# Two conditioned attention layers with rotary, masked softmax and residual projections

A Trainium2 kernel in raw Bass, and a series of changes to it. Each change is traced through the code, then its result is given.

The kernel runs a setup block and then, for each of two layers, the blocks `project`, `attend` and `finish`, with every engine written as its own stream and ordered by semaphores. In `attend`, four batches of four head groups form steps `s = b * NG + g`. For each step the tensor engine makes scores, multiplies probabilities by `v_aug` into `ACC`, and transposes the result through `TURN`; the scalar engine takes exponentials and copies `ACC` to `oT`, and the vector engine finds row maxima and writes `O`. `TURN` also carries the negated row maxima, which the scalar engine copies to `shift_rows[g]` and a DMA on the sync queue moves into `q_aug[g]`. Row maxima run two steps ahead of the scores (`LEAD = 2`), and each reuse of a PSUM bank or buffer is held by a count.

## The inputs

The reference program's inputs, by name, type and shape:

~~~text
x: float32 [4, 512, 256]
cond_2048: float32 [4, 512]
mask_BxS_ff1: float32 [4, 512]
L0_cond_pos: float32 [512, 1, 32]
L0_cond_rms_w: float32 [256]
L0_cond_w_cond: float32 [512, 512]
L0_cond_w_qkv: float32 [256, 768]
L0_cond_w_out: float32 [256, 256]
L1_cond_norm_w: float32 [256]
L1_cond_norm_b: float32 [256]
L1_cond_q_w: float32 [256, 256]
L1_cond_q_b: float32 [256]
L1_cond_k_w: float32 [256, 256]
L1_cond_k_b: float32 [256]
L1_cond_v_w: float32 [256, 256]
L1_cond_v_b: float32 [256]
L1_cond_emb_w: float32 [512, 512]
L1_cond_emb_b: float32 [512]
L1_cond_sb_norm_w: float32 [256]
L1_cond_sb_norm_b: float32 [256]
L1_cond_out_w: float32 [256, 256]
L1_cond_out_b: float32 [256]
~~~

## The kernel

This version passes the check below.

~~~python
from contextlib import ExitStack
import concourse.bass as bass
from concourse import mybir
F32 = mybir.dt.float32
F16 = mybir.dt.float16
ALU = mybir.AluOpType
ACT = mybir.ActivationFunctionType
AX = mybir.AxisListType
P = 128
B, S, C, H = 4, 512, 256, 16
DH = C // H
TPB = S // P
NT = B * TPB
CT = C // P
COND = 2 * C
KC = COND // P
G = 4
NG = H // G
W32 = 32
QT = TPB
KT = TPB
PAIRS = 2
EXPS = KT * PAIRS
MAXES = G * QT
HIGH_LOW = [(0, 0), (0, 1), (1, 0), (1, 1)]
ROW_MASK = 4 * DH
ROW_SHIFT = 96
MASK_UNIT = 64.0
MASK_VALUE = 1e6
RMS_W, NORM_W, NORM_B, Q_B, K_B, SBN_W, SBN_B, EMB_B, MASK = 0, 2, 4, 6, 8, 10, 12, 14, 18
VEC_ROWS = MASK + NT
def build(nc, x, cond, mask, pos, rms_w, w_cond, w_qkv, w_out, norm_w, norm_b, q_w, q_b, k_w, k_b,
          v_w, v_b, emb_w, emb_b, sbn_w, sbn_b, out_w, out_b, out):
    with ExitStack() as ctx:
        def sb(name, shape, dt=F32):
            return ctx.enter_context(nc.sbuf_tensor(name, shape, dt))
        def sem(name):
            return ctx.enter_context(nc.semaphore(name))
        bank = [ctx.enter_context(nc.psum_tensor(f"bank{i}", [P, 512], F32)) for i in range(4, 8)]
        score_bank = [ctx.enter_context(nc.psum_tensor(f"score{i}", [P, 2, 512], F32)) for i in range(2)]
        bank = [score_bank[0][:, 0, :], score_bank[0][:, 1, :], score_bank[1][:, 0, :],
                score_bank[1][:, 1, :]] + [t[:, :] for t in bank]
        MAX_BANKS, ACC, TURN = (4, 5), bank[6], bank[7]
        X = sb("X", [P, NT, C])
        V = sb("V", [P, NT, C])
        O = sb("O", [P, NT, C])
        XN = O
        xT = [sb(f"xT{i}", [P, CT, 512]) for i in range(2)]
        parts = [sb(f"parts{i}", [P, 2, 2 * CT, 512], F16) for i in range(2)]
        q_aug = [sb(f"q_aug{g}", [P, G, 512], F16) for g in range(NG)]
        k_aug = [sb(f"k_aug{g}", [P, G, 512], F16) for g in range(NG)]
        v_aug = [sb(f"v_aug{g}", [P, KT, G, W32]) for g in range(NG)]
        probs = [sb(f"probs{i}", [P, G, 512]) for i in range(KT)]
        oT = sb("oT", [P, 512])
        row_max = [sb(f"row_max{i}", [P, MAXES]) for i in range(2)]
        neg_max = [sb(f"neg_max{i}", [P, MAXES], F16) for i in range(2)]
        shift_rows = [sb(f"shift_rows{g}", [MAXES, P], F16) for g in range(NG)]
        inv_sum = sb("inv_sum", [P, QT, G, 1])
        wqkv = sb("wqkv", [P, CT, 3 * C])
        wo = sb("wo", [P, CT, C])
        wc = sb("wc", [P, KC, COND])
        wqkv1 = sb("wqkv1", [P, CT, 3 * C])
        wo1 = sb("wo1", [P, CT, C])
        vb_row = sb("vb_row", [P, C])
        ob_row = sb("ob_row", [P, C])
        ident = sb("ident", [P, P])
        ident16 = sb("ident16", [P, P], F16)
        vec_rows = sb("vec_rows", [VEC_ROWS, P])
        vec = sb("vec", [P, VEC_ROWS])
        cond_rows = sb("cond_rows", [B, COND])
        condT = sb("condT", [P, KC, B])
        ss_rows = sb("ss_rows", [B, COND])
        mod0_scale = sb("mod0_scale", [P, CT, B])
        mod0_shift = sb("mod0_shift", [P, CT, B])
        mod1 = sb("mod1", [P, KC, B])
        mod1_scale = sb("mod1_scale", [P, CT, B])
        mod1_shift = sb("mod1_shift", [P, CT, B])
        mask_row = sb("mask_row", [B, S])
        mask_hi = sb("mask_hi", [B, S], F16)
        mask_lo = sb("mask_lo", [B, S], F16)
        stats = sb("stats", [P, NT, 6])
        moments = sb("moments", [P, NT, 2])
        spread = sb("spread", [P, NT])
        rstd = sb("rstd", [P, NT])
        pos_rows = sb("pos_rows", [P, TPB, 2 * DH])
        pos_wide = [sb(f"pos_wide{i}", [P, P // DH, DH]) for i in range(2)]
        sinT = sb("sinT", [P, S])
        cosT = sb("cosT", [P, S])
        rotate = sb("rotate", [P, P])
        plain, with_cos = ([probs[0][:, 2 * j + i, :] for i in range(2)] for j in range(2))
        roped = [probs[1][:, i, :] for i in range(2)]
        aug_fill = sb("aug_fill", [P, 2])
        v_tmp = [sb(f"v_tmp{i}", [P, C]) for i in range(2)]
        y_out = [sb(f"y_out{i}", [P, C]) for i in range(2)]
        qk_dram = nc.dram_tensor("qk_parts", [B, 2, 2, C, S], F16, kind="Internal").ap()
        mask_dram = nc.dram_tensor("mask_parts", [2, B, S], F16, kind="Internal").ap()
        setup(nc, ctx, locals())
        for layer in range(2):
            project(nc, layer, locals())
            attend(nc, layer, locals())
            finish(nc, layer, locals())
class View:
    def __init__(self, names):
        self.__dict__.update(names)
def sems(ctx, nc, tag, *names):
    return [ctx.enter_context(nc.semaphore(f"{tag}_{n}")) for n in names]
def setup(nc, ctx, names):
    m = View(names)
    with ExitStack() as own:
        (small_in, wc_in, wl_in, ew_in, ident_made, const_made, vec_turned, vec_ready, cond_turned,
         cond_ready, ss_made, ss_copied, ss_turned, mod_step, mask_step, mask_out, emb_free, pos_wide_made,
         pos_turned, pos_copied, aug_made) = sems(
            own, nc, "set", "small_in", "wc_in", "wl_in", "ew_in", "ident_made", "const_made",
            "vec_turned", "vec_ready", "cond_turned", "cond_ready", "ss_made", "ss_copied", "ss_turned",
            "mod_step", "mask_step", "mask_out", "emb_free", "pos_wide_made", "pos_turned", "pos_copied", "aug_made")
        rows = [(RMS_W, m.rms_w), (NORM_W, m.norm_w), (NORM_B, m.norm_b), (Q_B, m.q_b), (K_B, m.k_b),
                (SBN_W, m.sbn_w), (SBN_B, m.sbn_b), (EMB_B, m.emb_b)]
        x_in = sems(own, nc, "set", *[f"x_in{b}" for b in range(B)])
        block = own.enter_context(nc.Block())
        @block.sync
        def _(sp):
            sp.dma_start(m.cond_rows[:, :], m.cond).then_inc(small_in, 16)
            for at, v in rows:
                n = v.shape[0] // P
                sp.dma_start(m.vec_rows[at:at + n, :], v.rearrange("(a p) -> a p", p=P)).then_inc(small_in, 16)
            sp.dma_start(m.vec_rows[MASK:MASK + NT, :], m.mask.rearrange("b (t p) -> (b t) p", p=P))\
                .then_inc(small_in, 16)
            sp.dma_start(m.mask_row[:, :], m.mask).then_inc(small_in, 16)
            sp.dma_start(m.pos_rows[:, :, :], m.pos.rearrange("(t p) o d -> p t (o d)", p=P)).then_inc(small_in, 16)
            for b in range(B):
                sp.dma_start(m.X[:, b * TPB:(b + 1) * TPB, :], m.x[b].rearrange("(t p) c -> p t c", p=P))\
                    .then_inc(x_in[b], 16)
            sp.wait_ge(emb_free, 1)
            sp.dma_start(m.wc[:, :, :], m.emb_w.rearrange("(k p) n -> p k n", p=P)).then_inc(ew_in, 16)
            sp.wait_ge(mask_step, 3)
            sp.dma_start(m.mask_dram[0], m.mask_hi[:, :]).then_inc(mask_out, 16)
            sp.dma_start(m.mask_dram[1], m.mask_lo[:, :]).then_inc(mask_out, 16)
            sp.wait_ge(mask_out, 32)
            for b in range(B):
                sp.wait_ge(x_in[b], 16)
        @block.scalar
        def _(act):
            act.dma_start(m.wc[:, :, :], m.w_cond.rearrange("(k p) n -> p k n", p=P)).then_inc(wc_in, 16)
            act.dma_start(m.wqkv[:, :, :], m.w_qkv.rearrange("(k p) n -> p k n", p=P)).then_inc(wl_in, 16)
            act.dma_start(m.wo[:, :, :], m.w_out.rearrange("(k p) n -> p k n", p=P)).then_inc(wl_in, 16)
            for i, w in enumerate((m.q_w, m.k_w, m.v_w)):
                act.dma_start(m.wqkv1[:, :, i * C:(i + 1) * C], w.rearrange("(k p) n -> p k n", p=P))\
                    .then_inc(wl_in, 16)
            act.dma_start(m.wo1[:, :, :], m.out_w.rearrange("(k p) n -> p k n", p=P)).then_inc(wl_in, 16)
            act.dma_start(m.vb_row[:, :], m.v_b.partition_broadcast(P)).then_inc(wl_in, 16)
            act.dma_start(m.ob_row[:, :], m.out_b.partition_broadcast(P)).then_inc(wl_in, 16)
            act.wait_ge(cond_turned, 2)
            act.wait_ge(ss_made, 1)
            act.activation(m.condT[:, :, :], m.TURN[:, 0:KC * B].rearrange("p (k b) -> p k b", b=B), ACT.Silu)\
                .then_inc(cond_ready, 1)
            act.wait_ge(wl_in, 16 * 8)
        @block.gpsimd
        def _(pool):
            for n, (t, v) in enumerate([(m.ident, 0.0), (m.ident16, 0.0)]):
                pool.memset(t[:, :], v).then_inc(ident_made, 1)
            pool.wait_ge(ident_made, 2)
            for t in (m.ident, m.ident16):
                pool.affine_select(out=t[:, :], in_=t[:, :], compare_op=ALU.not_equal, fill=1.0, base=0,
                                   pattern=[[-1, P]], channel_multiplier=1).then_inc(ident_made, 1)
            pool.memset(m.rotate[:, :], 0.0).then_inc(ident_made, 1)
            pool.wait_ge(ident_made, 5)
            halves = m.rotate[:, :].rearrange("p (h two d) -> p h two d", two=2, d=DH // 2)
            for half, (base, value) in enumerate([(-DH // 2, -1.0), (0, 1.0)]):
                pool.affine_select(out=halves[:, :, half, :], in_=halves[:, :, half, :], compare_op=ALU.not_equal,
                                   fill=value, base=base, pattern=[[-DH, P // DH], [-1, DH // 2]],
                                   channel_multiplier=1).then_inc(ident_made, 1)
            pool.memset(m.aug_fill[:, :], 0.0).then_inc(const_made, 1)
            pool.memset(m.probs[0][:, 0:2, :], 0.0).then_inc(const_made, 1)
            rows_of = [(0, ROW_MASK, MASK_UNIT), (0, ROW_MASK + 1, MASK_UNIT), (1, ROW_SHIFT, 1.0)]
            for n, (col, row, value) in enumerate(rows_of):
                pool.wait_ge(const_made, 2 + n)
                at = m.aug_fill[:, col:col + 1]
                pool.affine_select(out=at, in_=at, compare_op=ALU.not_equal, fill=value, base=-row,
                                   pattern=[[0, 1]], channel_multiplier=1).then_inc(const_made, 1)
            n = 2 + len(rows_of)
            for g in range(NG):
                pool.memset(m.v_aug[g][:, :, :, DH:W32], 0.0).then_inc(const_made, 1)
            pool.wait_ge(const_made, n + NG)
            for g in range(NG):
                pool.memset(m.v_aug[g][:, :, :, DH:DH + 1], 1.0).then_inc(const_made, 1)
            n += 2 * NG
            pool.wait_ge(wl_in, 16 * 8)
            pool.tensor_scalar(m.wqkv[:, :, 0:C], m.wqkv[:, :, 0:C], float(DH) ** -0.5, None, ALU.mult)\
                .then_inc(const_made, 1)
            pool.wait_ge(const_made, n + 1)
        @block.tensor
        def _(pe):
            pe.wait_ge(ident_made, 4)
            pe.wait_ge(small_in, 16 * (len(rows) + 4))
            nc.tensor.transpose(m.bank[0][:, 0:VEC_ROWS], m.vec_rows[:, :], m.ident[0:VEC_ROWS, 0:VEC_ROWS])\
                .then_inc(vec_turned, 1)
            for layer in range(2):
                if layer:
                    for t in range(TPB):
                        pe.wait_ge(pos_wide_made, 2 * (t + 1))
                        for i in range(2):
                            last = nc.tensor.transpose(m.bank[4 + i][:, t * P:(t + 1) * P],
                                                       m.pos_wide[i][:, :, :].rearrange("p h d -> p (h d)"),
                                                       m.ident[:, :])
                        last.then_inc(pos_turned, 1)
                    pe.wait_ge(cond_ready, 1)
                for k in range(KC):
                    last = nc.tensor.transpose(m.TURN[:, k * B:(k + 1) * B], m.cond_rows[:, k * P:(k + 1) * P],
                                               m.ident[0:B, 0:B])
                last.then_inc(cond_turned, 1)
                pe.wait_ge(cond_ready, 1 + layer)
                pe.wait_ge(ew_in if layer else wc_in, 16)
                if layer:
                    pe.wait_ge(ss_copied, 1)
                for k in range(KC):
                    last = nc.tensor.matmul(m.ACC[0:B, :], m.condT[:, k, :], m.wc[:, k, :],
                                            start=(k == 0), stop=(k == KC - 1))
                last.then_inc(ss_made, 1)
                pe.wait_ge(ss_copied, 1 + layer)
                for k in range(KC):
                    last = nc.tensor.transpose(m.bank[1 + layer][:, k * B:(k + 1) * B],
                                               m.ss_rows[:, k * P:(k + 1) * P], m.ident[0:B, 0:B])
                last.then_inc(ss_turned, 1)
        @block.vector
        def _(dve):
            dve.wait_ge(vec_turned, 1)
            dve.tensor_copy(m.vec[:, :], m.bank[0][:, 0:VEC_ROWS]).then_inc(vec_ready, 1)
            dve.wait_ge(const_made, 2 + 3)
            zeros = m.probs[0][:, 0:2, :].bitcast(F16).rearrange("p a (b n) -> p (a b) n", b=2)
            for g in range(NG):
                for i, aug in enumerate((m.q_aug, m.k_aug)):
                    dve.tensor_scalar(aug[g][:, :, :], zeros, m.aug_fill[:, i:i + 1], None, ALU.add)\
                       .then_inc(aug_made, 1)
            dve.wait_ge(aug_made, 2 * NG)
            dve.wait_ge(small_in, 16 * (len(rows) + 4))
            dve.tensor_scalar(m.mask_row[:, :], m.mask_row[:, :], -1.0, MASK_VALUE / MASK_UNIT, ALU.add, ALU.mult)\
                .then_inc(mask_step, 1)
            dve.wait_ge(mask_step, 1)
            dve.tensor_copy(m.mask_hi[:, :], m.mask_row[:, :]).then_inc(mask_step, 1)
            dve.wait_ge(mask_step, 2)
            dve.tensor_tensor(m.mask_lo[:, :], m.mask_row[:, :], m.mask_hi[:, :], ALU.subtract).then_inc(mask_step, 1)
            dve.wait_ge(cond_turned, 1)
            dve.tensor_copy(m.condT[:, :, :], m.TURN[:, 0:KC * B].rearrange("p (k b) -> p k b", b=B))\
                .then_inc(cond_ready, 1)
            dve.wait_ge(ss_made, 1)
            dve.tensor_copy(m.ss_rows[:, :], m.ACC[0:B, :]).then_inc(ss_copied, 1)
            dve.wait_ge(ss_copied, 1)
            dve.tensor_copy(spare_cell(m), m.vec[:, 0:1]).then_inc(emb_free, 1)
            dve.wait_ge(ss_turned, 1)
            dve.wait_ge(vec_ready, 1)
            ss = m.bank[1][:, 0:KC * B].rearrange("p (k b) -> p k b", b=B)
            for h in range(CT):
                dve.tensor_scalar(m.mod0_scale[:, h, :], ss[:, h, :], 1.0, m.vec[:, RMS_W + h:RMS_W + h + 1],
                                  ALU.add, ALU.mult).then_inc(mod_step, 1)
            dve.tensor_copy(m.mod0_shift[:, :, :], ss[:, CT:2 * CT, :]).then_inc(mod_step, 1)
            for t in range(TPB):
                if t:
                    dve.wait_ge(pos_turned, t)
                for i in range(2):
                    both = m.pos_rows[:, t, :].rearrange("p (d two) -> p two d", two=2)
                    dve.tensor_copy(m.pos_wide[i][:, :, :], both[:, i:i + 1, :].broadcast_to([P, P // DH, DH]))\
                       .then_inc(pos_wide_made, 1)
            for t in range(NT):
                if t % TPB == 0:
                    dve.wait_ge(x_in[t // TPB], 16)
                dve.bn_stats(m.stats[:, t, :], m.X[:, t, :]).then_inc(mod_step, 1)
            dve.wait_ge(mod_step, 3 + NT)
            for t in range(NT):
                dve.bn_aggr(m.moments[:, t, :], m.stats[:, t, :]).then_inc(mod_step, 1)
            done = 3 + 2 * NT
            dve.wait_ge(ss_made, 2)
            dve.tensor_copy(m.ss_rows[:, :], m.ACC[0:B, :]).then_inc(ss_copied, 1)
            dve.wait_ge(ss_turned, 2)
            es = m.bank[2][:, 0:KC * B].rearrange("p (k b) -> p k b", b=B)
            for k in range(KC):
                dve.tensor_scalar(m.mod1[:, k, :], es[:, k, :], m.vec[:, EMB_B + k:EMB_B + k + 1],
                                  1.0 if k < CT else 0.0, ALU.add, ALU.add).then_inc(mod_step, 1)
            dve.wait_ge(mod_step, done + KC)
            for h in range(CT):
                dve.tensor_scalar(m.mod1_scale[:, h, :], m.mod1[:, h, :], m.vec[:, SBN_W + h:SBN_W + h + 1], None,
                                  ALU.mult).then_inc(mod_step, 1)
                dve.scalar_tensor_tensor(m.mod1_shift[:, h, :], m.mod1[:, h, :],
                                         m.vec[:, SBN_B + h:SBN_B + h + 1], m.mod1[:, CT + h, :],
                                         ALU.mult, ALU.add).then_inc(mod_step, 1)
            dve.wait_ge(pos_turned, TPB)
            dve.tensor_copy(m.sinT[:, :], m.bank[4]).then_inc(pos_copied, 1)
            dve.tensor_copy(m.cosT[:, :], m.bank[5]).then_inc(pos_copied, 1)
            dve.wait_ge(pos_copied, 2)
            dve.wait_ge(mod_step, done + KC + 2 * CT)
def spare_cell(m):
    return m.spread[:, 0:1]
def normalise(dve, act, m, step, root, centred):
    if dve is not None:
        if centred:
            dve.tensor_scalar(m.spread[:, :], m.moments[:, :, 1], 1e-5, None, ALU.add).then_inc(step, 1)
        else:
            dve.tensor_tensor(m.rstd[:, :], m.moments[:, :, 0], m.moments[:, :, 0], ALU.mult).then_inc(step, 1)
            dve.wait_ge(step, 1)
            dve.scalar_tensor_tensor(m.spread[:, :], m.moments[:, :, 1], 1e-6, m.rstd[:, :],
                                     ALU.add, ALU.add).then_inc(step, 1)
        n = 1 if centred else 2
        dve.wait_ge(root, 1)
        dve.reciprocal(m.rstd[:, :], m.spread[:, :]).then_inc(step, 1)
        n += 1
        dve.wait_ge(step, n)
    if act is not None:
        act.wait_ge(step, 1 if centred else 2)
        act.activation(m.spread[:, :], m.spread[:, :], ACT.Sqrt).then_inc(root, 1)
def normal_tile(dve, m, src, t, centred):
    if centred:
        return dve.tensor_scalar(m.XN[:, t, :], src[:, t, :], m.moments[:, t, 0:1], m.rstd[:, t:t + 1],
                                 ALU.subtract, ALU.mult)
    return dve.tensor_scalar(m.XN[:, t, :], src[:, t, :], m.rstd[:, t:t + 1], None, ALU.mult)
def project(nc, layer, names):
    m = View(names)
    w = m.wqkv1 if layer else m.wqkv
    with ExitStack() as own:
        (step, root, xn_ready, x_turned, xT_ready, qk_made, plain_ready, rotated, sin_done, cos_done, rope_done,
         high_made, low_made, v_made, v_read, v_ready) = sems(
            own, nc, f"pr{layer}", "step", "root", "xn_ready", "x_turned", "xT_ready", "qk_made", "plain_ready",
            "rotated", "sin_done", "cos_done", "rope_done", "high_made", "low_made", "v_made", "v_read",
            "v_ready")
        parts_out = sems(own, nc, f"pr{layer}", *[f"parts_out{i}" for i in range(4 * CT)])
        block = own.enter_context(nc.Block())
        NQ = 2 * CT
        QK_BANKS, V_BANKS, ROT_BANKS = (2, 3), (4, 5), (6, 7)
        def part(n, hl):
            return m.parts[n // NQ % 2][:, hl, n % NQ, :]
        def bias(n):
            at = (Q_B if n % NQ < CT else K_B) + n % CT
            return m.vec[:, at:at + 1]
        def parts_free(engine, n):
            if n >= 2 * NQ:
                engine.wait_ge(parts_out[n % (2 * NQ)], 16 * (n // (2 * NQ)))
        @block.vector
        def _(dve):
            normalise(dve, None, m, step, root, bool(layer))
            for t in range(NT):
                normal_tile(dve, m, m.X, t, bool(layer)).then_inc(xn_ready, 1)
            def rope(n):
                f = m.roped[n % 2][:, :]
                dve.wait_ge(rotated, n + 1)
                if n >= 2:
                    dve.wait_ge(high_made, n - 1)
                    dve.wait_ge(low_made, n - 1)
                dve.tensor_tensor(f, m.bank[ROT_BANKS[n % 2]], m.sinT[:, :], ALU.mult).then_inc(sin_done, 1)
                dve.wait_ge(sin_done, n + 1)
                dve.wait_ge(cos_done, n + 1)
                dve.tensor_tensor(f, f, m.with_cos[n % 2][:, :], ALU.add).then_inc(rope_done, 1)
            def low(n):
                dve.wait_ge(high_made, n + 1)
                parts_free(dve, n)
                if layer:
                    ins = dve.scalar_tensor_tensor(part(n, 1), m.bank[QK_BANKS[n % 2]], bias(n), part(n, 0),
                                                   ALU.add, ALU.subtract)
                else:
                    ins = dve.tensor_tensor(part(n, 1), m.roped[n % 2][:, :], part(n, 0), ALU.subtract)
                ins.then_inc(low_made, 1)
            def v_bias(n):
                dve.wait_ge(v_made, n + 1)
                if n >= 2:
                    dve.wait_ge(v_ready, n - 1)
                dve.tensor_tensor(m.v_tmp[n % 2][:, :], m.bank[V_BANKS[n % 2]][:, 0:C], m.vb_row[:, :],
                                  ALU.add).then_inc(v_read, 1)
            for n in range(NQ * B):
                if layer:
                    low(n)
                    if n % NQ == NQ - 1:
                        for t in range(TPB):
                            v_bias(n // NQ * TPB + t)
                else:
                    rope(n)
                    if n:
                        low(n - 1)
            if not layer:
                low(NQ * B - 1)
        @block.scalar
        def _(act):
            normalise(None, act, m, step, root, bool(layer))
            def turn(b):
                for h in range(CT):
                    act.wait_ge(x_turned, CT * b + h + 1)
                    if b >= 2:
                        act.wait_ge(v_made, TPB * (b - 1))
                    if layer:
                        scale, shift = m.vec[:, NORM_W + h:NORM_W + h + 1], m.vec[:, NORM_B + h:NORM_B + h + 1]
                    else:
                        scale, shift = m.mod0_scale[:, h, b:b + 1], m.mod0_shift[:, h, b:b + 1]
                    act.activation(m.xT[b % 2][:, h, :], m.bank[h], ACT.Identity, bias=shift, scale=scale)\
                        .then_inc(xT_ready, 1)
            def plain(n):
                act.wait_ge(qk_made, n + 1)
                if n >= 2:
                    act.wait_ge(rotated, n - 1)
                    act.wait_ge(cos_done, n - 1)
                act.activation(m.plain[n % 2][:, :], m.bank[QK_BANKS[n % 2]], ACT.Copy).then_inc(plain_ready, 1)
            def high(n):
                parts_free(act, n)
                if layer:
                    act.wait_ge(qk_made, n + 1)
                    ins = act.activation(part(n, 0), m.bank[QK_BANKS[n % 2]], ACT.Identity, bias=bias(n))
                else:
                    act.wait_ge(rope_done, n + 1)
                    ins = act.activation(part(n, 0), m.roped[n % 2][:, :], ACT.Copy)
                ins.then_inc(high_made, 1)
            turn(0)
            for n in range(NQ * B):
                b = n // NQ
                if layer:
                    high(n)
                else:
                    plain(n)
                    if n:
                        high(n - 1)
                if n % NQ == NQ - 1:
                    if b + 1 < B:
                        turn(b + 1)
                    if not layer:
                        for t in range(TPB * b, TPB * (b + 1)):
                            act.wait_ge(v_made, t + 1)
                            act.activation(m.V[:, t, :], m.bank[V_BANKS[t % 2]][:, 0:C], ACT.Copy).then_inc(v_read, 1)
            if not layer:
                high(NQ * B - 1)
        @block.gpsimd
        def _(pool):
            if layer:
                for n in range(NT):
                    pool.wait_ge(v_read, n + 1)
                    pool.tensor_scalar(m.V[:, n, :], m.v_tmp[n % 2][:, :], m.vec[:, MASK + n:MASK + n + 1], None,
                                       ALU.mult).then_inc(v_ready, 1)
            else:
                for n in range(NQ * B):
                    pool.wait_ge(plain_ready, n + 1)
                    if n >= 2:
                        pool.wait_ge(rope_done, n - 1)
                    pool.tensor_tensor(m.with_cos[n % 2][:, :], m.plain[n % 2][:, :], m.cosT[:, :], ALU.mult)\
                        .then_inc(cos_done, 1)
        @block.tensor
        def _(pe):
            def turn(b):
                for h in range(CT):
                    if b:
                        pe.wait_ge(xT_ready, CT * (b - 1) + h + 1)
                    for t in range(TPB):
                        pe.wait_ge(xn_ready, TPB * b + t + 1)
                        last = nc.tensor.transpose(m.bank[h][:, t * P:(t + 1) * P],
                                                   m.XN[:, TPB * b + t, h * P:(h + 1) * P], m.ident[:, :])
                    last.then_inc(x_turned, 1)
            def queries_keys(n):
                if n >= 2:
                    pe.wait_ge(low_made if layer else plain_ready, n - 1)
                i = n % NQ
                for k in range(CT):
                    last = nc.tensor.matmul(m.bank[QK_BANKS[n % 2]], w[:, k, i * P:(i + 1) * P],
                                            m.xT[n // NQ % 2][:, k, :], start=(k == 0), stop=(k == CT - 1))
                last.then_inc(qk_made, 1)
            def rotate(n):
                pe.wait_ge(plain_ready, n + 1)
                if n >= 2:
                    pe.wait_ge(sin_done, n - 1)
                nc.tensor.matmul(m.bank[ROT_BANKS[n % 2]], m.rotate[:, :], m.plain[n % 2][:, :],
                                 start=True, stop=True).then_inc(rotated, 1)
            turn(0)
            for b in range(B):
                pe.wait_ge(xT_ready, CT * (b + 1))
                for n in range(NQ * b, NQ * (b + 1)):
                    queries_keys(n)
                    if n and not layer:
                        rotate(n - 1)
                if b + 1 < B:
                    turn(b + 1)
                for t in range(TPB):
                    n = TPB * b + t
                    if n >= 2:
                        pe.wait_ge(v_read, n - 1)
                    for k in range(CT):
                        last = nc.tensor.matmul(m.bank[V_BANKS[n % 2]][:, 0:C], m.xT[b % 2][:, k, t * P:(t + 1) * P],
                                                w[:, k, 2 * C:3 * C], start=(k == 0), stop=(k == CT - 1))
                    last.then_inc(v_made, 1)
            if not layer:
                rotate(NQ * B - 1)
        @block.sync
        def _(sp):
            for n in range(NQ * B):
                b, i = divmod(n, NQ)
                sp.wait_ge(low_made, n + 1)
                sp.dma_start(m.qk_dram[b, i // CT, :, (i % CT) * P:(i % CT + 1) * P, :]
                             .rearrange("l p t -> p l t"), m.parts[b % 2][:, :, i, :])\
                    .then_inc(parts_out[n % (2 * NQ)], 16)
            for out in parts_out:
                sp.wait_ge(out, 16 * B // 2)
def attend(nc, layer, names):
    m = View(names)
    LOADS = 8 + 2 * layer
    LEAD = 2
    with ExitStack() as own:
        (row_scores_made, max_made, shift_made, shift_turned, shift_copied,
         scores_made, exp_made, v_in, probs_used, acc_copied, o_turned, o_written, inv_made) = sems(
            own, nc, f"at{layer}", "row_scores_made", "max_made", "shift_made", "shift_turned",
            "shift_copied", "scores_made", "exp_made", "v_in", "probs_used", "acc_copied",
            "o_turned", "o_written", "inv_made")
        operands_in = sems(own, nc, f"at{layer}", *[f"operands_in{g}" for g in range(NG)])
        shift_in = sems(own, nc, f"at{layer}", *[f"shift_in{g}" for g in range(NG)])
        block = own.enter_context(nc.Block())
        turn16 = m.TURN.bitcast(F16)
        def after(b, g, groups):
            return b + (g + groups) // NG, (g + groups) % NG
        def batches(engine, body):
            with engine.Fori(0, B - 1) as b:
                body(b, False)
            body(B - 1, True)
        @block.sync
        def _(sp):
            def load(b, g):
                for r, (qp, kp) in enumerate(HIGH_LOW):
                    for aug, side, part in ((m.q_aug, 0, qp), (m.k_aug, 1, kp)):
                        sp.dma_start(aug[g][r * DH:(r + 1) * DH, :, :],
                                     m.qk_dram[b, side, part, g * G * DH:(g + 1) * G * DH, :]
                                     .rearrange("(h d) t -> d h t", d=DH)).then_inc(operands_in[g], 16)
                if layer:
                    for part in range(2):
                        row = ROW_MASK + part
                        sp.dma_start(m.k_aug[g][row:row + 1, :, :],
                                     m.mask_dram[part, bass.ds(b, 1), :].unsqueeze(1).broadcast_to([1, G, S]))\
                            .then_inc(operands_in[g], 16)
            def shift(b, g):
                sp.wait_ge(shift_copied, b * NG + g + 1)
                sp.dma_start(m.q_aug[g][ROW_SHIFT:ROW_SHIFT + 1, :, :], m.shift_rows[g][:, :])\
                    .then_inc(shift_in[g], 16)
            for g in range(NG):
                load(0, g)
            shift(0, 0)
            def body(b, last):
                for g in range(NG):
                    s = b * NG + g
                    if not (last and g == NG - 1):
                        shift(*after(b, g, 1))
                    if not last:
                        sp.wait_ge(scores_made, EXPS * (s + 1))
                        load(b + 1, g)
            batches(sp, body)
        @block.gpsimd
        def _(pool):
            def values(b, g):
                pool.tensor_copy(m.v_aug[g][:, :, :, 0:DH],
                                 m.V[:, bass.ds(b * TPB, TPB), g * G * DH:(g + 1) * G * DH]
                                 .rearrange("p t (h d) -> p t h d", d=DH)).then_inc(v_in, 1)
            for g in range(NG):
                values(0, g)
            def body(b, last):
                if last:
                    return
                for g in range(NG):
                    s = b * NG + g
                    pool.wait_ge(probs_used, KT + KT * (s + 1))
                    values(b + 1, g)
            batches(pool, body)
        @block.tensor
        def _(pe):
            def row_scores(b, g, j):
                h, q = divmod(j, QT)
                if j == 0:
                    pe.wait_ge(operands_in[g], 16 * LOADS * (b + 1))
                n = MAXES * (b * NG + g) + j
                if not (isinstance(n, int) and n < 2):
                    pe.wait_ge(max_made, n - 1)
                nc.tensor.matmul(m.bank[m.MAX_BANKS[j % 2]], m.q_aug[g][0:ROW_SHIFT, h, q * P:(q + 1) * P],
                                 m.k_aug[g][0:ROW_SHIFT, h, :], start=True, stop=True)\
                    .then_inc(row_scores_made, 1)
            def turn_shift(s, g, turned):
                pe.wait_ge(shift_made, s + 1)
                pe.wait_ge(o_written, turned)
                nc.tensor.transpose(turn16[0:MAXES, 0:P], m.neg_max[g % 2][:, :], m.ident16[:, :])\
                    .then_inc(shift_turned, 1)
            def scores(b, g, k, pair):
                n = EXPS * (b * NG + g) + 2 * k + pair
                if k == 0 and pair == 0:
                    pe.wait_ge(shift_in[g], 16 * (b + 1))
                pe.wait_ge(exp_made, n + 1)
                for i in range(2):
                    h = 2 * pair + i
                    last = nc.tensor.matmul(m.score_bank[pair][:, i, :],
                                            m.k_aug[g][0:ROW_SHIFT + 1, h, k * P:(k + 1) * P],
                                            m.q_aug[g][0:ROW_SHIFT + 1, h, :], start=True, stop=True)
                last.then_inc(scores_made, 1)
            def values(s, g, k):
                if k == 0:
                    pe.wait_ge(v_in, s + 1)
                    pe.wait_ge(acc_copied, s)
                pe.wait_ge(exp_made, 2 + EXPS * s + 2 * (k + 1))
                for h in range(G):
                    last = nc.tensor.matmul(m.ACC[W32 * h:W32 * (h + 1), :], m.v_aug[g][:, k, h, :],
                                            m.probs[k][:, h, :], start=(k == 0), stop=(k == KT - 1),
                                            tile_position=(0, W32 * h))
                last.then_inc(probs_used, 1)
            def turn_output(s, shifts):
                pe.wait_ge(acc_copied, s + 1)
                pe.wait_ge(shift_copied, shifts)
                pe.wait_ge(o_written, s)
                for q in range(QT):
                    last = nc.tensor.transpose(m.TURN[:, q * P:(q + 1) * P], m.oT[:, q * P:(q + 1) * P],
                                               m.ident[:, :])
                last.then_inc(o_turned, 1)
            for s in range(LEAD):
                for j in range(MAXES):
                    row_scores(0, s, j)
                if s == 0:
                    turn_shift(0, 0, 0)
            def body(b, last):
                for g in range(NG):
                    s = b * NG + g
                    ahead = not (last and g >= NG - LEAD)
                    final = last and g == NG - 1
                    for k in range(KT):
                        for pair in range(PAIRS):
                            scores(b, g, k, pair)
                            if pair == 0 and k > 0:
                                values(s, g, k - 1)
                            if pair == 0 and k == 0 and g > 0:
                                values(s - 1, g - 1, KT - 1)
                            if ahead:
                                for j in range(2):
                                    row_scores(*after(b, g, LEAD), 2 * (PAIRS * k + pair) + j)
                        if k == 1 and not final:
                            turn_shift(s + 1, (g + 1) % NG, s if g == 0 else s - 1)
                        if k == 2 and g > 0:
                            turn_output(s - 1, s + 2 - (1 if final else 0))
                values(b * NG + NG - 1, NG - 1, KT - 1)
                turn_output(b * NG + NG - 1, b * NG + NG + (0 if last else 1))
            batches(pe, body)
        @block.scalar
        def _(act):
            act.sem_inc(exp_made, 2)
            act.sem_inc(probs_used, KT)
            def copy_shift(b, g):
                act.wait_ge(shift_turned, b * NG + g + 1)
                act.wait_ge(shift_in[g], 16 * b)
                act.activation(m.shift_rows[g][:, :], turn16[0:MAXES, 0:P], ACT.Copy).then_inc(shift_copied, 1)
            def copy_output(s):
                act.wait_ge(probs_used, KT + KT * (s + 1))
                act.wait_ge(o_turned, s)
                act.activation(m.oT[:, :], m.ACC, ACT.Copy).then_inc(acc_copied, 1)
            copy_shift(0, 0)
            def body(b, last):
                for g in range(NG):
                    s = b * NG + g
                    for k in range(KT):
                        for pair in range(PAIRS):
                            act.wait_ge(scores_made, EXPS * s + 2 * k + pair + 1)
                            if pair == 0:
                                act.wait_ge(probs_used, KT * s + k + 1)
                            act.activation(m.probs[k][:, 2 * pair:2 * pair + 2, :], m.score_bank[pair][:, :, :],
                                           ACT.Exp).then_inc(exp_made, 1)
                        if k == 0 and g > 0:
                            copy_output(s - 1)
                        if k == 1 and not (last and g == NG - 1):
                            copy_shift(*after(b, g, 1))
                copy_output(b * NG + NG - 1)
            batches(act, body)
        @block.vector
        def _(dve):
            def maximum(s, g, j):
                dve.wait_ge(row_scores_made, MAXES * s + j + 1)
                if j == 0 and not (isinstance(s, int) and s < 2):
                    dve.wait_ge(shift_made, s - 1)
                dve.tensor_reduce(m.row_max[g % 2][:, j:j + 1], m.bank[m.MAX_BANKS[j % 2]], AX.X, ALU.max)\
                    .then_inc(max_made, 1)
            def negate(s, g):
                dve.wait_ge(max_made, MAXES * (s + 1))
                if not (isinstance(s, int) and s < 2):
                    dve.wait_ge(shift_turned, s - 1)
                dve.tensor_scalar(m.neg_max[g % 2][:, :], m.row_max[g % 2][:, :], -1.0, None, ALU.mult)\
                    .then_inc(shift_made, 1)
            def write_output(b, g):
                s = b * NG + g
                turned = m.TURN.rearrange("p (q h w) -> p q h w", q=QT, h=G)
                dve.wait_ge(o_turned, s + 1)
                dve.wait_ge(o_written, s)
                dve.reciprocal(m.inv_sum[:, :, :, :], turned[:, :, :, DH:DH + 1]).then_inc(inv_made, 1)
                dve.wait_ge(inv_made, s + 1)
                dve.tensor_tensor(m.O[:, bass.ds(b * TPB, TPB), g * G * DH:(g + 1) * G * DH]
                                  .rearrange("p t (h d) -> p t h d", d=DH),
                                  turned[:, :, :, 0:DH], m.inv_sum[:, :, :, :].broadcast_to([P, QT, G, DH]),
                                  ALU.mult).then_inc(o_written, 1)
            for s in range(LEAD):
                for j in range(MAXES):
                    maximum(s, s, j)
                negate(s, s)
            def body(b, last):
                for g in range(NG):
                    s = b * NG + g
                    ahead = not (last and g >= NG - LEAD)
                    for j in range(MAXES):
                        if ahead:
                            maximum(s + LEAD, (g + LEAD) % NG, j)
                        if j == 3 * QT + 1 and g > 0:
                            write_output(b, g - 1)
                    if ahead:
                        negate(s + LEAD, (g + LEAD) % NG)
                write_output(b, NG - 1)
            batches(dve, body)
def finish(nc, layer, names):
    m = View(names)
    w = m.wo1 if layer else m.wo
    with ExitStack() as own:
        (step, root, src_ready, turned, srcT_ready, y_made, y_added, stat_step, xb_added) = sems(
            own, nc, f"fi{layer}", "step", "root", "src_ready", "turned", "srcT_ready", "y_made", "y_added",
            "stat_step", "xb_added")
        y_out_done = sems(own, nc, f"fi{layer}", "y_out_done0", "y_out_done1")
        block = own.enter_context(nc.Block())
        src = m.XN if layer else m.O
        @block.gpsimd
        def _(pool):
            if layer:
                pool.tensor_tensor(m.X[:, :, :], m.X[:, :, :],
                                   m.ob_row[:, :].unsqueeze(1).broadcast_to([P, NT, C]), ALU.add)\
                    .then_inc(xb_added, 1)
        @block.vector
        def _(dve):
            if layer:
                for t in range(NT):
                    dve.bn_stats(m.stats[:, t, :], m.O[:, t, :]).then_inc(stat_step, 1)
                dve.wait_ge(stat_step, NT)
                for t in range(NT):
                    dve.bn_aggr(m.moments[:, t, :], m.stats[:, t, :]).then_inc(stat_step, 1)
                dve.wait_ge(stat_step, 2 * NT)
                normalise(dve, None, m, step, root, True)
                for t in range(NT):
                    normal_tile(dve, m, m.O, t, True).then_inc(src_ready, 1)
                dve.wait_ge(xb_added, 1)
            for t in range(NT):
                dve.wait_ge(y_made, t + 1)
                if layer:
                    if t >= 2:
                        dve.wait_ge(y_out_done[t % 2], 16 * (t // 2))
                    dst = m.y_out[t % 2][:, :]
                else:
                    dst = m.X[:, t, :]
                dve.tensor_tensor(dst, m.bank[2 + t % 2][:, 0:C], m.X[:, t, :], ALU.add).then_inc(y_added, 1)
                if not layer:
                    dve.wait_ge(y_added, t + 1)
                    dve.bn_stats(m.stats[:, t, :], m.X[:, t, :]).then_inc(stat_step, 1)
            if not layer:
                dve.wait_ge(stat_step, NT)
                for t in range(NT):
                    dve.bn_aggr(m.moments[:, t, :], m.stats[:, t, :]).then_inc(stat_step, 1)
                dve.wait_ge(stat_step, 2 * NT)
        @block.scalar
        def _(act):
            if layer:
                normalise(None, act, m, step, root, True)
            for b in range(B):
                for h in range(CT):
                    act.wait_ge(turned, CT * b + h + 1)
                    if b >= 2:
                        act.wait_ge(y_made, TPB * (b - 1))
                    if layer:
                        ins = act.activation(m.xT[b % 2][:, h, :], m.bank[h], ACT.Silu,
                                             bias=m.mod1_shift[:, h, b:b + 1], scale=m.mod1_scale[:, h, b:b + 1])
                    else:
                        ins = act.activation(m.xT[b % 2][:, h, :], m.bank[h], ACT.Copy)
                    ins.then_inc(srcT_ready, 1)
        @block.tensor
        def _(pe):
            def turn(b):
                for h in range(CT):
                    if b:
                        pe.wait_ge(srcT_ready, CT * (b - 1) + h + 1)
                    for t in range(TPB):
                        if layer:
                            pe.wait_ge(src_ready, TPB * b + t + 1)
                        last = nc.tensor.transpose(m.bank[h][:, t * P:(t + 1) * P],
                                                   src[:, TPB * b + t, h * P:(h + 1) * P], m.ident[:, :])
                    last.then_inc(turned, 1)
            turn(0)
            for b in range(B):
                if b + 1 < B:
                    turn(b + 1)
                pe.wait_ge(srcT_ready, CT * (b + 1))
                for t in range(TPB):
                    n = TPB * b + t
                    if n >= 2:
                        pe.wait_ge(y_added, n - 1)
                    for k in range(CT):
                        last = nc.tensor.matmul(m.bank[2 + n % 2][:, 0:C], m.xT[b % 2][:, k, t * P:(t + 1) * P],
                                                w[:, k, :], start=(k == 0), stop=(k == CT - 1))
                    last.then_inc(y_made, 1)
        @block.sync
        def _(sp):
            if layer:
                for t in range(NT):
                    b, q = divmod(t, TPB)
                    sp.wait_ge(y_added, t + 1)
                    sp.dma_start(m.out[b, q * P:(q + 1) * P, :], m.y_out[t % 2][:, :])\
                        .then_inc(y_out_done[t % 2], 16)
                for done in y_out_done:
                    sp.wait_ge(done, 16 * NT // 2)
_INS = ["x", "cond_2048", "mask_BxS_ff1", "L0_cond_pos", "L0_cond_rms_w", "L0_cond_w_cond", "L0_cond_w_qkv", "L0_cond_w_out",
        "L1_cond_norm_w", "L1_cond_norm_b", "L1_cond_q_w", "L1_cond_q_b", "L1_cond_k_w", "L1_cond_k_b",
        "L1_cond_v_w", "L1_cond_v_b", "L1_cond_emb_w", "L1_cond_emb_b", "L1_cond_sb_norm_w",
        "L1_cond_sb_norm_b", "L1_cond_out_w", "L1_cond_out_b"]
def kernel(**inputs):
    import numpy as np
    import concourse.bacc as bacc
    from concourse.bass_utils import run_bass_kernel_spmd
    nc = bacc.Bacc("TRN2", target_bir_lowering=False, num_devices=1)
    arrays, args = {}, []
    for name in _INS:
        a = np.ascontiguousarray(inputs[name])
        arrays[f"in_{name}"] = a
        args.append(nc.dram_tensor(f"in_{name}", a.shape, mybir.dt.from_np(a.dtype), kind="ExternalInput").ap())
    args.append(nc.dram_tensor("y", (B, S, C), F32, kind="ExternalOutput").ap())
    build(nc, *args)
    r = run_bass_kernel_spmd(nc, [arrays], core_ids=[0])
    return r.results[0]["y"]
~~~

## The check

Each version is built for the chip and then run in the instruction-level simulator with its race detector on. The run must end, and the outputs must be finite and agree with the reference within bounds. A version can fail by a data race (a PSUM bank conflict among them), a semaphore race, a deadlock, NaN or inf, wrong values, a read of memory that it has not written, or a refusal by the build. The simulator fills memory that was never written with NaN and refuses most reads of bytes that still belong to an earlier tile.

## Change 1, to the kernel above

~~~diff
--- before.py
+++ after.py
@@ -569,7 +569,7 @@
                     .then_inc(row_scores_made, 1)
             def turn_shift(s, g, turned):
                 pe.wait_ge(shift_made, s + 1)
-                pe.wait_ge(o_written, turned)
+                pe.wait_ge(o_written, 1 + turned)
                 nc.tensor.transpose(turn16[0:MAXES, 0:P], m.neg_max[g % 2][:, :], m.ident16[:, :])\
                     .then_inc(shift_turned, 1)
             def scores(b, g, k, pair):
@@ -586,7 +586,7 @@
             def values(s, g, k):
                 if k == 0:
                     pe.wait_ge(v_in, s + 1)
-                    pe.wait_ge(acc_copied, s)
+                    pe.wait_ge(acc_copied, 1 + s)
                 pe.wait_ge(exp_made, 2 + EXPS * s + 2 * (k + 1))
                 for h in range(G):
                     last = nc.tensor.matmul(m.ACC[W32 * h:W32 * (h + 1), :], m.v_aug[g][:, k, h, :],
@@ -594,9 +594,9 @@
                                             tile_position=(0, W32 * h))
                 last.then_inc(probs_used, 1)
             def turn_output(s, shifts):
-                pe.wait_ge(acc_copied, s + 1)
+                pe.wait_ge(acc_copied, 1 + s + 1)
                 pe.wait_ge(shift_copied, shifts)
-                pe.wait_ge(o_written, s)
+                pe.wait_ge(o_written, 1 + s)
                 for q in range(QT):
                     last = nc.tensor.transpose(m.TURN[:, q * P:(q + 1) * P], m.oT[:, q * P:(q + 1) * P],
                                                m.ident[:, :])
@@ -632,13 +632,15 @@
         def _(act):
             act.sem_inc(exp_made, 2)
             act.sem_inc(probs_used, KT)
+            act.sem_inc(acc_copied, 1)
+            act.sem_inc(o_turned, 1)
+            act.sem_inc(o_written, 1)
             def copy_shift(b, g):
                 act.wait_ge(shift_turned, b * NG + g + 1)
-                act.wait_ge(shift_in[g], 16 * b)
                 act.activation(m.shift_rows[g][:, :], turn16[0:MAXES, 0:P], ACT.Copy).then_inc(shift_copied, 1)
             def copy_output(s):
                 act.wait_ge(probs_used, KT + KT * (s + 1))
-                act.wait_ge(o_turned, s)
+                act.wait_ge(o_turned, 1 + s)
                 act.activation(m.oT[:, :], m.ACC, ACT.Copy).then_inc(acc_copied, 1)
             copy_shift(0, 0)
             def body(b, last):
@@ -674,8 +676,8 @@
             def write_output(b, g):
                 s = b * NG + g
                 turned = m.TURN.rearrange("p (q h w) -> p q h w", q=QT, h=G)
-                dve.wait_ge(o_turned, s + 1)
-                dve.wait_ge(o_written, s)
+                dve.wait_ge(o_turned, 1 + s + 1)
+                dve.wait_ge(o_written, 1 + s)
                 dve.reciprocal(m.inv_sum[:, :, :, :], turned[:, :, :, DH:DH + 1]).then_inc(inv_made, 1)
                 dve.wait_ge(inv_made, s + 1)
                 dve.tensor_tensor(m.O[:, bass.ds(b * TPB, TPB), g * G * DH:(g + 1) * G * DH]
~~~

The change starts `acc_copied`, `o_turned` and `o_written` at one by `sem_inc` on the scalar engine, raises their waits by one, and drops the `shift_in[g]` wait from `copy_shift`. Two things are to be checked: whether every wait on the three semaphores still stands for the same event, and whether the DMA out of `shift_rows[g]` has finished before `copy_shift` rewrites it.

Near its start the scalar engine's stream runs `act.sem_inc(acc_copied, 1)`, `act.sem_inc(o_turned, 1)` and `act.sem_inc(o_written, 1)`, with no wait ahead of them. Seven waits read these semaphores: `acc_copied` in `values` and `turn_output`, `o_turned` in `copy_output` and `write_output`, `o_written` in `turn_shift`, `turn_output` and `write_output`. Each now carries `1 +` its old count. A wait for `1 + s` needs the opening increment and `s` real events, so each stands for the event it stood for.

`copy_shift(b, g)` rewrites `shift_rows[g]`, read by the DMA of batch `b - 1`. `scores(b - 1, g, 0, 0)` waits for `shift_in[g]` at `16 * b`, in step `4 * b + g - 4`. The transpose that `copy_shift(b, g)` awaits through `shift_turned` comes in step `4 * b + g - 1`, later in the tensor engine's stream. Only one DMA per `shift_in[g]` is open, since the next needs `shift_copied`; the Trainium skill's page "DMA: Bandwidth & Descriptors" states that the full 16 means the data has landed. The rows are free before the rewrite.

Verdict: it passes the check.

Result: the version passed the check.

## Change 2, on top of change 1

~~~diff
--- before.py
+++ after.py
@@ -569,7 +569,7 @@
                     .then_inc(row_scores_made, 1)
             def turn_shift(s, g, turned):
                 pe.wait_ge(shift_made, s + 1)
-                pe.wait_ge(o_written, 1 + turned)
+                pe.wait_ge(o_written, turned)
                 nc.tensor.transpose(turn16[0:MAXES, 0:P], m.neg_max[g % 2][:, :], m.ident16[:, :])\
                     .then_inc(shift_turned, 1)
             def scores(b, g, k, pair):
~~~

The change lowers the `o_written` threshold in `turn_shift` from `1 + turned` to `turned`, while `o_written` still starts at one. Two things are to be checked: whether `write_output` has finished reading `TURN` before the `turn_shift` transpose overwrites it in groups with `g > 0`, and whether the same order holds at `g == 0`, where the preceding `write_output` follows the last `negate` of its batch.

In step `s` the tensor engine calls `turn_shift(s + 1, ...)` at `k == 1`, which waits for `shift_made` at `s + 2`, so `negate(s + 1)` is done. The vector engine issues that `negate` at the end of step `s - 1`. With `g > 0`, the latest `turn_output` before the call is number `s - 2`. Its `write_output` stands at `j == 13` of step `s - 1`, or, for `g == 1`, at the end of the preceding batch. Either way it precedes that `negate`. The Trainium skill's page "PSUM — Partial Sum Buffer" calls VectorE's queue strict FIFO, so the read of `TURN` is over.

At `g == 0`, with `b >= 1`, the read is `write_output(b - 1, 3)`, issued after `negate(s + 1)`. The lowered wait admits `s - 1` writes and does not cover it. But `row_scores` for step `s + 2` comes first: `j` runs to 7 before `turn_shift`, and `pe.wait_ge(max_made, n - 1)` then asks for `16 * (s + 2) + 6`. That needs six reductions of step `s`, all issued behind `write_output(b - 1, 3)` in the same FIFO. The order holds there too.

Verdict: it passes the check.

Result: the version passed the check.

## Change 3, to the kernel above

~~~diff
--- before.py
+++ after.py
@@ -569,7 +569,7 @@
                     .then_inc(row_scores_made, 1)
             def turn_shift(s, g, turned):
                 pe.wait_ge(shift_made, s + 1)
-                pe.wait_ge(o_written, turned)
+                pe.wait_ge(o_written, 1 + turned)
                 nc.tensor.transpose(turn16[0:MAXES, 0:P], m.neg_max[g % 2][:, :], m.ident16[:, :])\
                     .then_inc(shift_turned, 1)
             def scores(b, g, k, pair):
~~~

The change raises the `o_written` threshold in `turn_shift` from `turned` to `1 + turned` and leaves the increments of `o_written` as they were. Two things are to be checked: whether `turn_shift(0, 0, 0)`, issued ahead of the loop, can see `o_written` reach one, and whether each `turn_shift` inside `body` waits only for a `write_output` that can run before it.

`o_written` starts at 0 and is incremented only by the last `tensor_tensor` of `write_output`. Ahead of the loop the tensor engine runs sixteen `row_scores(0, 0, j)` and then `turn_shift(0, 0, 0)`, where `pe.wait_ge(o_written, 1 + turned)` asks for 1. `write_output(0, 0)` first waits for `o_turned` at 1, and that comes from `turn_output(0, ...)` in step 1 of the loop, behind the halted wait. The vector engine does not even reach it: `maximum(1, 1, 0)` waits for `row_scores_made` at 17, and only 16 were made. The scalar engine stands in `copy_shift(0, 0)` for `shift_turned` at 1. Every path leads back to the tensor engine's wait, so the circle is closed.

Inside `body`, step `s` with `g > 0` passes `s - 1`, so the wait asks for `s` writes, the last being `write_output` number `s - 1`. Its `turn_output(s - 1, ...)` stands at `k == 2`, after `turn_shift` at `k == 1`. With `g == 0` the wait asks for `s + 1` writes, and the `turn_output` of the last of them lies in step `s + 1`. These waits cannot be met either, but the one ahead of the loop is reached first.

Verdict: it deadlocks.

Result: the version deadlocked.

~~~text
DeadlockException: Deadlock detected!
simulate(): machine quiescent with 19 timeline(s) still parked — deadlock:
  core 0 I-1240: parked on DeviceAcquire { device: Engine { engine: PE, component: WAIT_STAGE }, role: OTHER, parts: DeviceParts { mask: 65535, mode: 0 } }
  core 0 I-1240: parked on SemWait { wait: SyncWait { sync_type: semaphore, id: 160, ant_name: Some("at0_o_written"), wait_mode: sem_ge_imm, wait_value: Some(1), wait_reg: None }, receive_overhead_ns: 29 }
  core 0 I-1242: parked on DeviceAcquire { device: Engine { engine: PE, component: WAIT_STAGE }, role: OTHER, parts: DeviceParts { mask: 65535, mode: 0 } }
  core 0 I-2171: parked on SemWait { wait: SyncWait { sync_type: semaphore, id: 152, ant_name: Some("at0_shift_turned"), wait_mode: sem_ge_imm, wait_value: Some(1), wait_reg: None }, receive_overhead_ns: 4 }
[cut]
~~~
